# A change to a kernel

A Trainium2 kernel in Tile for eight cores. Each change is traced through the code before it is run; then its result is given, and at the end why.

## The inputs

From the reference program:

~~~python
kernel_name = 'mk_rec_standalone_d1_rec_r8_a6d737'
~~~

The reference program's inputs, by name, type and shape, before any split over the cores:

~~~text
r_x: bfloat16 [1024, 50, 300]
r_label_embedding: bfloat16 [1024, 200, 300]
L0_rec_w1: bfloat16 [300, 8]
L0_rec_b1: bfloat16 [8]
L0_rec_w2: bfloat16 [8, 1]
L0_rec_w3: bfloat16 [300, 8]
L0_rec_b3: bfloat16 [8]
L0_rec_w4: bfloat16 [8, 1]
L0_rec_w5: bfloat16 [600, 300]
L0_rec_b5: bfloat16 [300]
L0_rec_w6: bfloat16 [300, 300]
L0_rec_b6: bfloat16 [300]
L0_rec_w7: bfloat16 [44850, 300]
L0_rec_b7: bfloat16 [300]
L0_rec_w8: bfloat16 [600, 300]
L0_rec_b8: bfloat16 [300]
L0_rec_v: bfloat16 [300, 4]
~~~

## The kernel

This version passes the check below.

~~~python
import numpy as np
import ml_dtypes
import concourse.bass as bass
from concourse import mybir
from concourse.masks import make_identity
dt = mybir.dt
BF = dt.bfloat16
F32 = dt.float32
OP = mybir.AluOpType
AF = mybir.ActivationFunctionType
AX = mybir.AxisListType
S8 = ("core_a", "core_b", "hbm")
GROUPS = [list(range(8))]
E = 300
T, R = 6, 8
PAD = -4294967295.0
SPLIT = [(3, 12), (3, 12)] + [(3, 12)] * 3 + [(4, 9), (5, 6), (6, 6)]
PIECES = ((0, 3), (3, 6), (6, 8))
QC = ((0, 1), (2, 3))
def input_shard_spec():
    return {"r_x": (S8, None, None), "r_label_embedding": (S8, None, None)}
def _tables():
    blocks = []
    for jb in range(38):
        lo, hi = 1 + R * jb, min(R * jb + R, 299)
        j0 = min(lo, 292)
        for ib in range(50):
            i0 = T * ib
            if i0 >= hi:
                continue
            blocks.append((i0, j0, lo, hi))
    assert len(blocks) <= 1024
    idx = np.zeros((8, 128, 4 + T), np.int32)
    msk = np.zeros((8, 128, T, R), np.float32)
    for n in range(1024):
        c, p = n % 8, n // 8
        i0, j0, lo, hi = blocks[n] if n < len(blocks) else (0, 1, 1, 0)
        idx[c, p, 0], idx[c, p, 1], idx[c, p, 8], idx[c, p, 9] = i0, j0, E + i0, E + j0
        for a in range(T):
            i = i0 + a
            idx[c, p, 2 + a] = i * (599 - i) // 2 + j0 - i - 1
            for t in range(R):
                j = j0 + t
                if lo <= j <= hi and i < j:
                    msk[c, p, a, t] = 1.0
    assert idx.min() >= 0 and idx[:, :, 2:8].max() + R <= 44850
    return idx, msk
def kernel(tc, ins, outs):
    nc = tc.nc
    x, lab, w7 = ins["r_x"], ins["r_label_embedding"], ins["L0_rec_w7"]
    W = {k: ins["L0_rec_" + k] for k in ("w1", "b1", "w2", "w3", "b3", "w4", "w5", "b5", "w6", "b6", "b7", "w8", "b8", "v")}
    idx_np, msk_np = _tables()
    idx_d = nc.inline_tensor(idx_np, name="pair_idx")
    msk_d = nc.inline_tensor(msk_np, name="pair_msk")
    cst = np.zeros((128, 128 + 128), np.float32)
    for p in range(128):
        cst[p, (p % 16) * 8:(p % 16) * 8 + 8] = 1.0
        cst[p, 128 + (p % 8) * 16 + p // 8] = 1.0
    cst_d = nc.inline_tensor(cst.astype(ml_dtypes.bfloat16), name="sel_cst")
    bm_np = np.zeros((100, 6), np.float32)
    bm_np[:50, 0] = 1.0
    bm_np[50:, 1] = 1.0
    for k in range(2):
        for h in range(2):
            bm_np[16 * (k + 1) * h:16 * (k + 1) * (h + 1), 2 + 2 * k + h] = 1.0
    bm_d = nc.inline_tensor(bm_np, name="half_msk")
    hdr = [nc.dram_tensor(f"h_all{q}", [len(QC[q]), E, 256], BF) for q in range(2)]
    with (
        tc.sbuf_pool(name="const", bufs=1) as cp,
        tc.sbuf_pool(name="work", bufs=2) as wk,
        tc.psum_pool(name="ps", bufs=1) as pp,
    ):
        mine = [cp.tile([16, hi - lo, 200], BF, name=f"mine{lo}") for lo, hi in PIECES]
        every = [nc.dram_tensor(f"res_all{lo}", [8, hi - lo, 16, 200], BF) for lo, hi in PIECES]
        frs = [cp.tile([128, E], BF, name=f"fr{s}") for s in range(8)]
        with (
            tc.collective(
                replica_groups=GROUPS,
                shared_outs=[h[:, :, :] for h in hdr] + [f[:] for f in frs] + [e[:, :, :, :] for e in every],
                sems=11 + len(PIECES),
            ) as cc,
        ):
            _body(tc, nc, cc, cp, wk, pp, x, lab, w7, W, idx_d, msk_d, cst_d, bm_d, hdr, mine, every, frs, outs)
def _body(tc, nc, cc, cp, wk, pp, x, lab, w7, W, idx_d, msk_d, cst_d, bm_d, hdr, mine, every, frs, outs):
    V, A, G, P, SP = nc.vector, nc.scalar, nc.gpsimd, nc.tensor, nc.sync
    big = lambda nm: wk.tile([128, 25, E], BF, name=nm, tag="big", bufs=4)
    def psum(shape, dtype, nm, tag="mm", bufs=3):
        return pp.tile(shape, dtype, name=nm, tag=tag, bufs=bufs)
    xq = []
    def load_x(q, parts):
        xt = big(f"xt{q}")[0:100, 0:16, :]
        for lo, hi in parts:
            d = SP.dma_start(out=xt[:, lo:hi, :], in_=x[32 * q + 2 * lo:32 * q + 2 * hi].rearrange("(g t) n e -> (t n) g e", t=2))
        xq.append(xt)
        return d
    w13 = cp.tile([100, 2, 3, 8], BF, name="w13")
    w24 = cp.tile([128, 2, 8], BF, name="w24")
    b13 = cp.tile([64, 2, 8], BF, name="b13")
    it = cp.tile([128, 4 + T], dt.int32, name="it")
    row = lambda k: W[k].rearrange("t o -> (t o)")[None, :].to_broadcast([128, 8]) if len(W[k].shape) == 2 else W[k][None, :].to_broadcast([128, 8])
    with nc.allow_non_contiguous_dma(reason="small weights"):
        for h, a in enumerate(("w1", "w3")):
            A.dma_start(out=w13[:, h], in_=W[a][:, :].rearrange("(c p) t -> p c t", p=100))
        A.dma_start(out=w24[:, 0], in_=row("w2"))
        load_x(0, ((0, 8), (8, 16)))
        SP.dma_start(out=w24[:, 1], in_=row("w4"))
        load_x(1, ((0, 16),))
        pid = G.partition_id()
        G.dma_start(out=it[:], in_=idx_d[bass.ds(pid, 1), :, :].rearrange("a p n -> (a p) n"))
        for h in range(2):
            for k, a in enumerate((("b1", "w2"), ("b3", "w4"))[h]):
                G.dma_start(out=b13[32 * h:32 * h + 32, k], in_=row(a)[0:32])
    bm = cp.tile([100, 6], F32, name="bm")
    SP.dma_start(out=bm[:], in_=bm_d[:, :])
    w5 = cp.tile([100, 6 * E + 28], BF, name="w5")
    SP.dma_start(out=w5[:, 0:6 * E].rearrange("p (c e) -> p c e", c=6), in_=W["w5"][:, :].rearrange("(c p) e -> p c e", p=100))
    load_x(2, ((0, 16),))
    br = cp.tile([9, 100], BF, name="br")
    for k, b in enumerate(("b5", "b6", "b7")):
        SP.dma_start(out=br[3 * k:3 * k + 3, :], in_=W[b][:].rearrange("(c e) -> c e", c=3))
    load_x(3, ((0, 16),))
    mk = cp.tile([128, T, R], F32, name="mk")
    pid2 = SP.partition_id()
    SP.dma_start(out=mk[:], in_=msk_d[bass.ds(pid2, 1), :, :, :].rearrange("a p n m -> (a p) n m"))
    cs = cp.tile([128, 256], BF, name="cs")
    SP.dma_start(out=cs[:], in_=cst_d[:, :])
    b8 = cp.tile([1, E], BF, name="b8")
    SP.dma_start(out=b8[:], in_=W["b8"][:].rearrange("(o e) -> o e", o=1))
    sel = cs[:, 0:128]
    gat = cs[:, 128:256].rearrange("p (g b) -> p g b", g=8)
    w6 = cp.tile([100, 3, E], BF, name="w6")
    w8 = cp.tile([100, 6, E], BF, name="w8")
    lts = []
    st = {}
    def load_label(s_, gate):
        lt = big(f"lt{s_}")
        for lo, hi in ((0, 13), (13, 25)):
            d = SP.dma_start(out=lt[:, lo:hi, :], in_=lab[16 * s_:16 * (s_ + 1), :, :].rearrange("b (g k) u -> (b g) k u", g=8)[:, lo:hi, :])
            if lo == 0:
                tc.add_manual_dep(d.ins, gate.ins.name, mybir.DependencyInfo(mybir.DependencyClass.Sync, mybir.DependencyReason.DATA), reason="keep the DMA queues short for the exchanges")
        lts.append(lt)
    with tc.manual_schedule():
        warm = cp.tile([128, 256], BF, name="warm")
        V.memset(warm[:], 0.0)
        ones = cp.tile([1, 128], BF, name="ones")
        V.memset(ones[:], 1.0)
        ident = cp.tile([128, 128], BF, name="ident")
        make_identity(nc, ident[:])
        idf = cp.tile([100, 100], F32, name="idf")
        make_identity(nc, idf[:])
        V.memset(w5[:, 6 * E:], 0.0)
        base = cp.tile([128, E], BF, name="base")
        V.memset(base[:], 0.0)
        bTb = cp.tile([100, 3], BF, name="bTb")
        xTs = [cp.tile([100, 828], BF, name=f"xT{k}") for k in range(6)]
        for xT in xTs:
            V.memset(xT[:, 800:], 0.0)
        tl = cp.tile([1, 8], F32, name="tl")
        A.activation(tl[:], ones[0:1, 0:8], AF.Exp)
        scb = psum([128, 64, 2, 2], F32, "scb", "res", 1)
        scs = scb[:]
        pw_ = psum([128, 256], F32, "pwarm", "acc", 2)
        def busy(n):
            for _ in range(n):
                P.matmul(pw_[:], lhsT=warm[:, 0:128], rhs=warm[:, 0:256], start=True, stop=True)
        busy(18)
        def mask_ops(q):
            Q = q // 2
            nf = len(QC[Q])
            xu = xq[q].bitcast(dt.uint16)
            if q == QC[Q][0]:
                st["am", Q] = wk.tile([100, 32], F32, name="am")
                st.setdefault(("zz", Q), None)
                if st["zz", Q] is None:
                    st["zz", Q] = wk.tile([100, 2, 64], F32, name="zz")
            am, zz = st["am", Q], st["zz", Q]
            mm = wk.tile([100, 16, 284], dt.uint16, name="mm", tag="prod")
            flat = mm[:].rearrange("p g n -> p (g n)")
            m1, m2, m3, m4 = [flat[:, 16 * o:16 * (o + n)].rearrange("p (g n) -> p g n", g=16) for o, n in ((0, 150), (150, 76), (226, 38), (264, 20))]
            m1h = [lambda e, g=g: e.tensor_tensor(out=m1[:, g], in0=xu[:, g, 0:150], in1=xu[:, g, 150:300], op=OP.bitwise_or) for g in (slice(0, 8), slice(8, 16))]
            if q != 2:
                m1h[1](G)
            if q == 3:
                m1h[0](G)
            yield
            if q < 3:
                m1h[0](V)
            if q == 2:
                yield
            if q == 2:
                m1h[1](V)
                yield
            V.tensor_tensor(out=m2, in0=m1[:, :, 0:76], in1=m1[:, :, 74:150], op=OP.bitwise_or)
            yield
            V.tensor_tensor(out=m3, in0=m2[:, :, 0:38], in1=m2[:, :, 38:76], op=OP.bitwise_or)
            yield
            V.tensor_tensor(out=m4, in0=m3[:, :, 0:20], in1=m3[:, :, 18:38], op=OP.bitwise_or)
            yield
            V.tensor_scalar(m4, m4, 0x7FFF, None, op0=OP.bitwise_and)
            yield
            o = 16 * (q - QC[Q][0])
            V.tensor_reduce(out=am[:, o:o + 16], in_=m4, axis=AX.X, op=OP.max)
            yield
            if q == QC[Q][-1]:
                n = 16 * nf
                V.tensor_scalar(zz[:, 1, 0:2 * n].rearrange("p (h g) -> p h g", h=2), am[:, None, 0:n].to_broadcast([100, 2, n]), 0.0, PAD, op0=OP.is_equal, op1=OP.mult)
            yield
        def step(gen, n=1):
            for _ in range(n):
                next(gen, None)
        pbds = [cp.tile([100, 4, 144 * len(QC[q])], BF, name=f"pbd{q}") for q in range(2)]
        ms = [mask_ops(q) for q in range(4)]
        for q in range(2):
            V.memset(pbds[q][:], 0.0)
        step(ms[0], 1)
        step(ms[1], 1)
        vi = cp.tile([128, T * 4], BF, name="vi")
        vj = cp.tile([128, R * 4], BF, name="vj")
        off = lambda k: bass.IndirectOffsetOnAxis(ap=it[:, k:k + 1], axis=0)
        G.indirect_dma_start(out=vi[:], out_offset=None, in_=W["v"][:, :], in_offset=off(0))
        G.indirect_dma_start(out=vj[:], out_offset=None, in_=W["v"][:, :], in_offset=off(1))
        wt = [cp.tile([128, R, E], BF, name=f"wt{a}") for a in range(T)]
        def load_w7(a):
            st["w7", a] = G.indirect_dma_start(out=wt[a][:].rearrange("p r e -> p (r e)"), out_offset=None, in_=w7[:, :], in_offset=off(2 + a))
        for a in range(4):
            load_w7(a)
        gp = cp.tile([128, T, R, 4], F32, name="gp")
        sela = cp.tile([128, 128, 8], BF, name="sela")
        gg = cp.tile([128, T, R], F32, name="gg")
        def pair_tables():
            vj4 = vj[:].rearrange("p (r c) -> p r c", c=4)
            for a in range(T):
                G.tensor_tensor(out=gp[:, a], in0=vj4, in1=vi[:, None, a * 4:(a + 1) * 4].to_broadcast([128, R, 4]), op=OP.mult)
        def make_sela():
            st["sela"] = G.tensor_copy(sela[:], ident[:, :, None].to_broadcast([128, 128, 8]))
        def pair_g():
            V.tensor_reduce(out=gg[:], in_=gp[:], axis=AX.X, op=OP.add)
            V.tensor_tensor(out=gg[:], in0=gg[:], in1=mk[:], op=OP.mult)
        todo = {0: [], 1: [], 2: []}
        for a_ in range(T):
            for t_ in range(R):
                todo[2 if (a_, t_) in ((4, 5), (5, 1), (5, 5)) else 1 if t_ in (3, 4, 6) or (a_, t_) == (4, 1) else 0].append((a_, t_))
        def scale(eng, n):
            for _ in range(min(n, len(todo[eng]))):
                a, t = todo[eng].pop(0)
                o, sc = wt[a][:, t, :], gg[:, a, t:t + 1]
                if eng == 2:
                    G.tensor_scalar(o, o, sc, None, op0=OP.mult)
                elif eng == 1:
                    A.activation(o, o, AF.Copy, scale=sc)
                else:
                    V.tensor_scalar(o, o, sc, None, op0=OP.mult)
        wab = cp.tile([100, 3, 2, 2], BF, name="wab")
        bz = cp.tile([64, 1], F32, name="bz")
        bT = cp.tile([100, 9], F32, name="bT")
        def score_weights():
            wp = cp.tile([100, 3, 2, 8], F32, name="wp")
            ws = cp.tile([100, 3, 2], F32, name="ws")
            V.tensor_tensor(out=wp[:], in0=w13[:].rearrange("p h c t -> p c h t"), in1=w24[0:100, None].to_broadcast([100, 3, 2, 8]), op=OP.mult)
            V.tensor_reduce(out=ws[:], in_=wp[:], axis=AX.X, op=OP.add)
            V.tensor_copy(wab[:, :, :, 0], ws[:])
            V.tensor_tensor(out=wab[:, :, :, 1], in0=ws[:], in1=wab[:, :, :, 0], op=OP.subtract)
        def score_bias():
            bp = cp.tile([64, 8], F32, name="bp")
            V.tensor_tensor_reduce(out=bp[:], in0=b13[:, 0], in1=b13[:, 1], scale=1.0, scalar=0.0, op0=OP.mult, op1=OP.add, accum_out=bz[:])
        def bias_T():
            pbt = psum([100, 9], BF, "pbt")
            P.transpose(pbt[:], br[:], ident[0:9, 0:9])
            V.tensor_copy(bT[:], pbt[:])
            V.tensor_copy(bTb[:], pbt[:, 6:9])
        def tr(u, cs_=range(3)):
            q, hf = u // 2, u % 2
            for c in cs_:
                pt = psum([100, 8, 100], BF, "pt", *(("acc", 2) if c == 1 else ("tp", 2)))
                if c == 2:
                    busy(2)
                for g in range(8):
                    P.transpose(pt[:, g, :], xq[q][:, 8 * hf + g, c * 100:(c + 1) * 100], ident[0:100, 0:100])
                xT = xTs[3 * hf + c][:, 0:800].rearrange("p (g m) -> p g m", g=8)
                if c == 1 and u not in (2, 3):
                    V.tensor_copy(xT, pt[:])
                else:
                    A.copy(xT, pt[:])
        def score(u):
            for g in range(8):
                for c in range(3):
                    P.matmul(scs[:, 8 * u + g], lhsT=xTs[3 * (u % 2) + c][:, g * 100:g * 100 + 128], rhs=wab[:, c].rearrange("p h l -> p (h l)"), start=(c == 0), stop=(c == 2), skip_group_check=True)
        def zsum(Q):
            n = 16 * len(QC[Q])
            if ("zz", Q) not in st:
                st["zz", Q] = wk.tile([100, 2, 64], F32, name="zz")
            V.tensor_reduce(out=st["zz", Q][:, 0, 0:2 * n].rearrange("p (h g) -> p g h", h=2), in_=scs[0:100, 16 * QC[Q][0]:16 * QC[Q][0] + n], axis=AX.X, op=OP.add)
        def z0(Q):
            nf = len(QC[Q])
            n = 32 * nf
            zz = st["zz", Q]
            zt = psum([64, 2, 100], F32, "zt")
            for k in range(2):
                P.transpose(zt[0:n, k, :], zz[:, k, 0:n], idf[:])
            s = wk.tile([64, 100], F32, name="s")
            A.activation(s[0:n], zt[0:n, 0, :], AF.Exp, bias=bz[0:n])
            st["s", Q] = s, zt
        def z1(Q):
            n = 32 * len(QC[Q])
            s, zt = st["s", Q]
            s2 = wk.tile([64, 2, 50], F32, name="s2")
            nm = wk.tile([64, 2], F32, name="nm")
            for t in range(2):
                V.tensor_tensor_reduce(out=s2[0:n, t], in0=zt[0:n, 1, 50 * t:50 * t + 50], in1=s[0:n, 50 * t:50 * t + 50], scale=-1.0, scalar=3.0e38, op0=OP.add, op1=OP.min, accum_out=nm[0:n, t:t + 1])
            pe = wk.tile([64, 2, 50], F32, name="pe")
            sm = wk.tile([64, 2], F32, name="sm")
            for t in range(2):
                A.activation(pe[0:n, t, :], s2[0:n, t], AF.Exp, scale=-1.0, bias=nm[0:n, t:t + 1], accum_out=sm[0:n, t:t + 1])
            st["pe", Q] = pe, sm
        def z2(Q):
            n = 32 * len(QC[Q])
            pe, sm = st["pe", Q]
            rs = wk.tile([64, 2], F32, name="rs")
            V.reciprocal(rs[0:n], sm[0:n])
            pb = wk.tile([64, 2, 50], BF, name="pb")
            V.tensor_tensor(out=pb[0:n], in0=pe[0:n], in1=rs[0:n, :, None].to_broadcast([n, 2, 50]), op=OP.mult)
            st["pb", Q] = pb
        def z3(Q):
            nf = len(QC[Q])
            n = 32 * nf
            pb = st["pb", Q]
            ptr = psum([100, 64], BF, "ptr")
            P.transpose(ptr[:, 0:n], pb[0:n].rearrange("p t n -> p (t n)"), ident[0:n, 0:n])
            pv = pbds[Q][:].rearrange("p j (i x) -> p j i x", x=36)
            for t in range(2):
                V.tensor_scalar(pv[:, :, :, 2 * t:2 * t + 2], ptr[:, 0:n].rearrange("p (h j i) -> p j i h", h=2, j=4), bm[:, t:t + 1], None, op0=OP.mult)
        def pool_q(Q):
            ni = 4 * len(QC[Q])
            pq = psum([128, E], F32, "pq")
            for i in range(ni):
                for j in range(4):
                    g = ni * j + i
                    P.matmul(pq[32 * j:32 * j + 32, :], lhsT=pbds[Q][:, j, 32 * i:32 * i + 32], rhs=xq[QC[Q][g // 16]][:, g % 16, :], start=(i == 0), stop=(i == ni - 1), tile_position=(0, 32 * j), skip_group_check=True)
            qs = wk.tile([128, E], BF, name="qs")
            A.copy(qs[:], pq[:])
            st["qs", Q] = qs
        def q_tr(Q):
            nf = len(QC[Q])
            qs = st["qs", Q]
            pt = psum([100, 3, 128], BF, "qt")
            for c in range(3):
                P.transpose(pt[:, c, :], qs[:, c * 100:(c + 1) * 100], ident[:])
            qT = wk.tile([100, 2, 3, 64], BF, name="qT")
            pv = pt[:].rearrange("p c (j y h) -> p h c j y", j=4, h=2)
            for h in range(2):
                V.tensor_copy(qT[:, h, :, 0:32 * nf].rearrange("p c (j y) -> p c j y", j=4), pv[:, h, :, :, 0:8 * nf])
            st["qT", Q] = qT
        hTs = [cp.tile([100, 3, 64], BF, name=f"hT{h}") for h in range(2)]
        def dense_h(Q, mid=lambda: None):
            dense_mm(Q)
            dense_out(Q, mid)
        def dense_mm(Q):
            n = 32 * len(QC[Q])
            qT = st["qT", Q]
            ph = st["ph", Q] = psum([128, 3, 64], F32, "ph")
            for c in range(3):
                for k in range(6):
                    P.matmul(ph[:, c, 0:n], lhsT=w5[:, k * E + c * 100:k * E + c * 100 + 128], rhs=qT[:, k // 3, k % 3, 0:n], start=(k == 0), stop=(k == 5))
        def dense_out(Q, mid=lambda: None):
            nf = len(QC[Q])
            n = 32 * nf
            ph = st["ph", Q]
            hq = cp.tile([100, nf, 3, 32], BF, name=f"hq{Q}")
            V.tensor_tensor(out=hq[:].rearrange("p f c b -> p c f b"), in0=ph[0:100, :, 0:n].rearrange("p c (f b) -> p c f b", f=nf), in1=bT[:, 0:3, None, None].to_broadcast([100, 3, nf, 32]), op=OP.add)
            inc = cc.remote_dma_broadcast_einops(hdr[Q][:, :, :].rearrange("f (c p) (r b) -> f c p r b", c=3, r=8), hq[:], remote_sem=cc.sems[Q], repeat="R p f c b -> S f c p R b")
            mid()
            cc.wait_inc(cc.sems[Q], inc, acquire=[hdr[Q][:, :, :]])
            st["hq", Q] = hq
            if Q == 0:
                h_copy(Q)
        def h_copy(Q):
            nf = len(QC[Q])
            n = 32 * nf
            A.copy(hTs[Q][:, :, 0:n].rearrange("p c (f b) -> p f c b", f=nf), st["hq", Q][:])
        hab = {}
        def expand(k):
            src = hdr[k // 2][:, :, :].rearrange("f e n -> (f e) n")
            ha = cp.tile([128, T, 256], BF, name=f"ha{k}")
            hb = cp.tile([128, R, 256], BF, name=f"hb{k}")
            o = (8, 9) if k % 2 else (0, 1)
            st["ha", k] = G.indirect_dma_start(out=ha[:].rearrange("p t b -> p (t b)"), out_offset=None, in_=src, in_offset=off(o[0]))
            st["hb", k] = G.indirect_dma_start(out=hb[:].rearrange("p t b -> p (t b)"), out_offset=None, in_=src, in_offset=off(o[1]))
            hab[k] = ha, hb
        xas = {}
        def make_xa(s_, a):
            q, hf = s_ // 2, s_ % 2
            ha, hb = hab[q]
            xa = wk.tile([128, R, 128], BF, name="xa", bufs=8)
            bv = hb[:].rearrange("p t (r f b) -> p t r f b", r=8, f=2)[:, :, :, hf, :]
            av = ha[:].rearrange("p t (r f b) -> p t r f b", r=8, f=2)[:, :, :, hf, :]
            V.tensor_tensor(out=xa[:].rearrange("p t (r b) -> p t r b", r=8), in0=bv, in1=av[:, a:a + 1].to_broadcast([128, R, 8, 16]), op=OP.mult)
            xas[s_, a] = xa
        tr(0)
        score_weights()
        tr(1)
        step(ms[0], 2)
        score(0)
        tr(2)
        step(ms[0], 5)
        score(1)
        tr(3)
        step(ms[1], 2)
        score(2)
        tr(4, (0,))
        step(ms[1], 5)
        score(3)
        zsum(0)
        tr(4, (2,))
        busy(6)
        step(ms[2], 1)
        score_bias()
        z0(0)
        z1(0)
        tr(4, (1,))
        tr(5, (0,))
        z2(0)
        step(ms[2], 1)
        busy(6)
        z3(0)
        bias_T()
        step(ms[2], 1)
        tr(5, (1,))
        pool_q(0)
        step(ms[2], 2)
        score(4)
        q_tr(0)
        step(ms[2], 2)
        tr(5, (2,))
        pair_tables()
        step(ms[3], 1)
        dense_mm(0)
        dense_out(0)
        step(ms[2], 2)
        score(5)
        expand(0)
        for a in range(4, T):
            load_w7(a)
        expand(1)
        tr(6, (0, 1))
        pair_g()
        tr(6, (2,))
        scale(0, 5)
        tr(7, (0,))
        scale(1, 1)
        score(6)
        scale(0, 5)
        busy(2)
        tr(7, (1, 2))
        scale(1, 2)
        scale(0, 5)
        busy(2)
        score(7)
        scale(1, 6)
        scale(2, 3)
        busy(12)
        scale(0, 5)
        make_xa(0, 0)
        def cross_mm(s_, a):
            if a == 0:
                st["pf", s_] = psum([128, E], F32, "pf", "acc", 2)
            for t in range(R):
                st["cm", s_, a] = P.matmul(st["pf", s_][:], lhsT=xas[s_, a][:, t, :], rhs=wt[a][:, t, :], start=(a == 0 and t == 0), stop=(a == T - 1 and t == R - 1))
        def send_f(s_):
            fs = wk.tile([128, E], BF, name="fs")
            A.copy(fs[:], st["pf", s_][:])
            sem = cc.sems[3 + s_]
            inc = cc.remote_dma_broadcast_einops(frs[s_][:], fs[:], remote_sem=sem, rearrange="R (S b) e -> S (R b) e")
            cc.wait_inc(sem, inc, acquire=[frs[s_][:]])
        def base_bias():
            pbo = psum([1, E], F32, "pbo")
            for c in range(3):
                P.matmul(pbo[:], lhsT=bTb[:, c:c + 1], rhs=w8[:, 3 + c, :], start=(c == 0), stop=(c == 2))
            bo = cp.tile([1, E], BF, name="bo")
            V.tensor_tensor(out=bo[:], in0=pbo[:], in1=b8[:], op=OP.add)
            st["bo"] = bo
        def make_base(h):
            f6 = cp.tile([100, 3, 64], BF, name=f"f6{h}")
            pf6 = psum([100, 3, 64], F32, "pf6")
            for c in range(3):
                for k in range(3):
                    P.matmul(pf6[:, c, :], lhsT=w6[:, k, c * 100:(c + 1) * 100], rhs=hTs[h][:, k, :], start=(k == 0), stop=(k == 2))
            V.tensor_tensor(out=f6[:], in0=pf6[:], in1=bT[:, 3:6, None].to_broadcast([100, 3, 64]), op=OP.add)
            st["f6", h] = f6
        def make_base2(h):
            f6 = st["f6", h]
            pbt_ = psum([128, E], F32, "pbase")
            pb = pbt_[64 * h:64 * h + 64, :]
            kw = dict(tile_position=(0, 64 * h), skip_group_check=True)
            for c in range(3):
                P.matmul(pb, lhsT=f6[:, c, :], rhs=w8[:, c, :], start=(c == 0), stop=False, **kw)
            P.matmul(pb, lhsT=ones[:, 0:64], rhs=st["bo"][:], start=False, stop=True, **kw)
            A.copy(base[64 * h:64 * h + 64], pb)
        def out8_a(s_):
            pT = psum([100, 3, 128], F32, "pT")
            for c in range(3):
                P.matmul(pT[:, c, :], lhsT=frs[s_][:, c * 100:(c + 1) * 100], rhs=sel, start=True, stop=True)
            f7 = wk.tile([100, 3, 128], BF, name="f7")
            st["f7i", s_] = A.copy(f7[:], pT[:])
            st["f7", s_] = f7
        def out8_b(s_):
            f7 = st["f7", s_]
            po = psum([128, E], F32, "po")
            P.matmul(po[:], lhsT=sela[:, 16 * s_:16 * s_ + 16, :].rearrange("p b g -> p (b g)"), rhs=base[:], start=True, stop=False)
            for c in range(3):
                P.matmul(po[:], lhsT=f7[:, c, :], rhs=w8[:, 3 + c, :], start=False, stop=(c == 2))
            ob = wk.tile([128, E], BF, name="ob")
            A.copy(ob[:], po[:])
            st["ob", s_] = ob
            st["rr", s_] = wk.tile([128, 25], F32, name="rr", bufs=4)
            st["prod", s_] = wk.tile([128, 16, E], BF, name="prod", tag="prod")
        def lab_pool(s_, lo, hi):
            lt, ob, prod = lts[s_], st["ob", s_], st["prod", s_]
            NA, NP = SPLIT[s_]
            ks = list(range(NA, NA + NP, 2))
            if hi < 9:
                ks = ks[:len(ks) // 2]
            elif lo:
                ks = ks[len(ks) // 2:]
            for k in ks:
                n = min(2, NA + NP - k)
                st["lp", s_, lo] = G.tensor_tensor(out=prod[:, k:k + n, :], in0=lt[:, k:k + n, :], in1=ob[:, None, :].to_broadcast([128, n, E]), op=OP.mult)
        def lab_mul(s_):
            lt, ob, prod = lts[s_], st["ob", s_], st["prod", s_]
            NA = SPLIT[s_][0]
            V.tensor_tensor(out=prod[:, 0:NA, :], in0=lt[:, 0:NA, :], in1=ob[:, None, :].to_broadcast([128, NA, E]), op=OP.mult)
        def lab_ttr(s_, lo, hi):
            lt, ob, rr = lts[s_], st["ob", s_], st["rr", s_]
            for k in range(max(25 - hi, sum(SPLIT[s_])), 25 - lo):
                junk = wk.tile([128, E], BF, name="junk")
                V.tensor_tensor_reduce(out=junk[:], in0=lt[:, k, :], in1=ob[:], scale=1.0, scalar=0.0, op0=OP.mult, op1=OP.add, accum_out=rr[:, k:k + 1])
        def lab_acc(s_, lo, hi):
            prod, rr = st["prod", s_], st["rr", s_]
            for k in range(lo, min(hi, sum(SPLIT[s_]))):
                junk2 = wk.tile([128, E], BF, name="junk2")
                A.activation(junk2[:], prod[:, k, :], AF.Copy, accum_out=rr[:, k:k + 1])
        def fold_v(s_, lo, hi):
            lt, ob = lts[s_], st["ob", s_]
            V.tensor_tensor(out=lt[:, lo:hi, :], in0=lt[:, lo:hi, :], in1=ob[:, None, :].to_broadcast([128, hi - lo, E]), op=OP.mult)
        def fold_g(s_, lo, hi):
            lt, ob = lts[s_], st["ob", s_]
            for k in range(lo, hi, 2):
                n = min(2, hi - k)
                G.tensor_tensor(out=lt[:, k:k + n, :], in0=lt[:, k:k + n, :], in1=ob[:, None, :].to_broadcast([128, n, E]), op=OP.mult)
        def fold_p(s_, lo, hi, w=15):
            lt = lts[s_]
            pz = psum([128, hi - lo, w], F32, "pz", "tp", 2)
            for c in range(0, E, w):
                P.matmul(pz[:], lhsT=ident[:], rhs=lt[:, lo:hi, c:c + w], start=(c == 0), stop=(c + w == E))
            return pz
        def fold_r(s_, lo, hi, pz):
            with nc.allow_low_precision("rounded once, as the other results are"):
                V.tensor_reduce(out=st["rr", s_][:, lo:hi], in_=pz[:], axis=AX.X, op=OP.add)
        def fold_a(s_, lo, hi):
            lt, rr = lts[s_], st["rr", s_]
            for k in range(lo, hi):
                junk2 = wk.tile([128, E], BF, name="junk2")
                A.activation(junk2[:], lt[:, k, :], AF.Copy, accum_out=rr[:, k:k + 1])
        def fold_t(s_, lo, hi):
            lt, ob, rr = lts[s_], st["ob", s_], st["rr", s_]
            for k in range(lo, hi):
                junk = wk.tile([128, E], BF, name="junk")
                V.tensor_tensor_reduce(out=junk[:], in0=lt[:, k, :], in1=ob[:], scale=1.0, scalar=0.0, op0=OP.mult, op1=OP.add, accum_out=rr[:, k:k + 1])
        def fin_a(s_):
            rb = wk.tile([128, 25], BF, name="rb")
            V.tensor_copy(rb[:], st["rr", s_][:])
            st["rb", s_] = rb
        def fin_b(s_):
            rb = st["rb", s_]
            pres = psum([16, 200], F32, "pres", "res", 1)
            st["pres", s_] = pres
            for g in range(8):
                P.matmul(pres[:, g * 25:(g + 1) * 25], lhsT=gat[:, g, :], rhs=rb[:], start=True, stop=True)
        def fin_c(s_):
            pres = st["pres", s_]
            for i, (lo, hi) in enumerate(PIECES):
                if lo <= s_ < hi:
                    A.copy(mine[i][:, s_ - lo, :], pres[:])
                if s_ == hi - 1:
                    sem = cc.sems[11 + i]
                    inc = cc.remote_dma_broadcast_einops(every[i][:, :, :, :], mine[i][:], remote_sem=sem, repeat="R p s f -> S R s p f")
                    cc.wait_inc(sem, inc, acquire=[every[i][:, :, :, :]])
                    SP.dma_start(out=outs[0][:, :].rearrange("(r s p) k -> r s (p k)", p=16, s=8)[:, lo:hi, :], in_=every[i][:, :, :, :].rearrange("r s p k -> r s (p k)"))
        make_xa(0, 1)
        hooks = {}
        for w_, k in ((w6, "w6"), (w8, "w8")):
            d = SP.dma_start(out=w_[:], in_=W[k][:, :].rearrange("(c p) e -> p c e", p=100))
            tc.add_manual_dep(d.ins, st["ha", 0].ins.name, mybir.DependencyInfo(mybir.DependencyClass.Sync, mybir.DependencyReason.DATA), reason="behind the first exchange")
        def hook(s_, a):
            def add(fn):
                hooks[s_, a] = fn
            return add
        @hook(0, 0)
        def _():
            scale(1, 3)
            make_xa(0, 2)
            make_xa(0, 3)
        @hook(0, 1)
        def _():
            scale(0, 3)
            scale(1, 4)
            make_xa(0, 4)
        @hook(0, 2)
        def _():
            scale(0, 3)
            scale(1, 3)
            make_xa(0, 5)
            load_label(0, st["ha", 1])
        @hook(0, 3)
        def _():
            step(ms[3], 8)
            zsum(1)
        @hook(0, 4)
        def _():
            base_bias()
        @hook(0, 5)
        def _():
            z0(1)
        @hook(1, 0)
        def _():
            z1(1)
            z2(1)
            make_base(0)
        @hook(1, 1)
        def _():
            z3(1)
            make_base2(0)
        @hook(1, 2)
        def _():
            pool_q(1)
        @hook(1, 3)
        def _():
            q_tr(1)
        @hook(1, 4)
        def _():
            dense_h(1)
        @hook(2, 2)
        def _():
            h_copy(1)
        @hook(3, 0)
        def _():
            make_base(1)
        @hook(4, 0)
        def _():
            make_base2(1)
        for s_ in range(8):
            nx = s_ + 1 < 8
            for a in range(T):
                cross_mm(s_, a)
                hooks.get((s_, a), lambda: None)()
                if a == 0:
                    if s_ >= 3:
                        fin_a(s_ - 3)
                    if s_ >= 2:
                        lab_ttr(s_ - 2, 6, 25)
                        lab_acc(s_ - 2, 4, 9)
                if a == 3 and s_ >= 3:
                    fin_b(s_ - 3)
                if nx and s_ == 0:
                    if a == 4:
                        make_xa(1, 0)
                    if a == 5:
                        for k in range(1, 4):
                            make_xa(1, k)
                elif s_ == 1 and a == 0:
                    make_xa(1, 4)
                    make_xa(1, 5)
                if s_ == 3:
                    if a >= 2 and a < 5:
                        make_xa(4, 2 * a - 4)
                        make_xa(4, 2 * a - 3)
                elif nx and a < 4 and s_ > 0:
                    for k in ((0, 1), (2,), (3,), (4,))[a]:
                        make_xa(s_ + 1, k)
                if a == 2 and s_ >= 1:
                    out8_a(s_ - 1)
                    if s_ >= 2:
                        load_label(s_, st["cm", s_, 1] if s_ != 3 else st["hb", 2])
                    if s_ >= 2:
                        lab_acc(s_ - 2, 9, 11)
                if a == 3 and s_ >= 1:
                    out8_b(s_ - 1)
                    if s_ >= 2:
                        lab_acc(s_ - 2, 11, 16)
                    if nx:
                        lab_mul(s_ - 1)
                        lab_pool(s_ - 1, 0, 3)
                        lab_ttr(s_ - 1, 0, 1)
                    else:
                        fold_v(6, 0, 5)
                        fold_v(6, 5, 10)
                        fold_v(6, 10, 15)
                        fold_g(6, 19, 25)
                        fold_t(6, 15, 19)
                if a == 4 and s_ >= 3:
                    fin_c(s_ - 3)
                if a == 4 and nx and s_ > 0 and s_ != 3:
                    make_xa(s_ + 1, 5)
                if a == 4 and s_ >= 1:
                    if nx:
                        lab_ttr(s_ - 1, 1, 6)
                    else:
                        fold_a(6, 0, 2)
            send_f(s_)
            if s_ == 0:
                make_sela()
                load_label(1, st["sela"])
            else:
                if s_ in (2, 3):
                    expand(s_)
                if nx:
                    lab_acc(s_ - 1, 0, 4)
                    lab_pool(s_ - 1, 3, 9)
        fin_a(5)
        pv_ = psum([128, 256], F32, "pv_", "acc", 2)
        def busy2(n):
            for _ in range(n):
                P.matmul(pv_[:], lhsT=warm[:, 0:128], rhs=warm[:, 0:256], start=True, stop=True)
        pz = fold_p(6, 5, 10)
        pz5 = fold_p(6, 10, 15)
        fold_a(6, 2, 5)
        out8_a(7)
        pz6 = fold_p(6, 19, 23)
        busy2(1)
        out8_b(7)
        fold_r(6, 5, 10, pz)
        fold_r(6, 10, 15, pz5)
        fin_b(5)
        fin_c(5)
        fold_a(6, 23, 25)
        fold_r(6, 19, 23, pz6)
        fold_v(7, 0, 5)
        fold_g(7, 20, 25)
        busy2(4)
        fold_v(7, 5, 8)
        z0_ = fold_p(7, 0, 5)
        fin_a(6)
        fold_a(7, 5, 8)
        fold_v(7, 8, 15)
        fin_b(6)
        fold_a(7, 20, 22)
        busy2(2)
        z1_ = fold_p(7, 8, 15)
        fold_v(7, 15, 20)
        fold_r(7, 0, 5, z0_)
        z2_ = fold_p(7, 22, 25)
        fold_r(7, 8, 15, z1_)
        z3_ = fold_p(7, 15, 20)
        fold_r(7, 22, 25, z2_)
        fold_r(7, 15, 20, z3_)
        fin_c(6)
        fin_a(7)
        fin_b(7)
        fin_c(7)
~~~

## The check

Each version is built for the chip and then run in the instruction-level simulator with its race detector on. The run must end, and the outputs must be finite and agree with the reference within bounds. A version can fail by a data race, a semaphore race, a deadlock, NaN or inf, wrong values, a read of memory that it has not written, or a refusal by the build. The simulator fills memory that was never written with NaN and refuses most reads of bytes that still belong to an earlier tile. Tile gives a tile its slot at its first write; tiles of one tag take their slots in the order in which the code first writes them, while other ready work may be reordered; a deadlock over slots is found when the kernel is built.

## Change 1, to the kernel above

~~~diff
--- before.py
+++ after.py
@@ -16,7 +16,7 @@
 PAD = -4294967295.0
 SPLIT = [(3, 12), (3, 12)] + [(3, 12)] * 3 + [(4, 9), (5, 6), (6, 6)]
 PIECES = ((0, 3), (3, 6), (6, 8))
-QC = ((0, 1), (2, 3))
+QC = ((0,), (1,), (2, 3))
 def input_shard_spec():
     return {"r_x": (S8, None, None), "r_label_embedding": (S8, None, None)}
 def _tables():
@@ -64,7 +64,7 @@
         for h in range(2):
             bm_np[16 * (k + 1) * h:16 * (k + 1) * (h + 1), 2 + 2 * k + h] = 1.0
     bm_d = nc.inline_tensor(bm_np, name="half_msk")
-    hdr = [nc.dram_tensor(f"h_all{q}", [len(QC[q]), E, 256], BF) for q in range(2)]
+    hdr = [nc.dram_tensor(f"h_all{q}", [len(QC[q]), E, 256], BF) for q in range(3)]
     with (
         tc.sbuf_pool(name="const", bufs=1) as cp,
         tc.sbuf_pool(name="work", bufs=2) as wk,
@@ -96,6 +96,7 @@
     w13 = cp.tile([100, 2, 3, 8], BF, name="w13")
     w24 = cp.tile([128, 2, 8], BF, name="w24")
     b13 = cp.tile([64, 2, 8], BF, name="b13")
+    b13s = cp.tile([32, 2, 8], BF, name="b13s")
     it = cp.tile([128, 4 + T], dt.int32, name="it")
     row = lambda k: W[k].rearrange("t o -> (t o)")[None, :].to_broadcast([128, 8]) if len(W[k].shape) == 2 else W[k][None, :].to_broadcast([128, 8])
     with nc.allow_non_contiguous_dma(reason="small weights"):
@@ -105,6 +106,9 @@
         load_x(0, ((0, 8), (8, 16)))
         SP.dma_start(out=w24[:, 1], in_=row("w4"))
         load_x(1, ((0, 16),))
+        for h in range(2):
+            for k, a in enumerate((("b1", "w2"), ("b3", "w4"))[h]):
+                SP.dma_start(out=b13s[16 * h:16 * h + 16, k], in_=row(a)[0:16])
         pid = G.partition_id()
         G.dma_start(out=it[:], in_=idx_d[bass.ds(pid, 1), :, :].rearrange("a p n -> (a p) n"))
         for h in range(2):
@@ -165,7 +169,7 @@
                 P.matmul(pw_[:], lhsT=warm[:, 0:128], rhs=warm[:, 0:256], start=True, stop=True)
         busy(18)
         def mask_ops(q):
-            Q = q // 2
+            Q = min(q, 2)
             nf = len(QC[Q])
             xu = xq[q].bitcast(dt.uint16)
             if q == QC[Q][0]:
@@ -178,19 +182,15 @@
             flat = mm[:].rearrange("p g n -> p (g n)")
             m1, m2, m3, m4 = [flat[:, 16 * o:16 * (o + n)].rearrange("p (g n) -> p g n", g=16) for o, n in ((0, 150), (150, 76), (226, 38), (264, 20))]
             m1h = [lambda e, g=g: e.tensor_tensor(out=m1[:, g], in0=xu[:, g, 0:150], in1=xu[:, g, 150:300], op=OP.bitwise_or) for g in (slice(0, 8), slice(8, 16))]
-            if q != 2:
-                m1h[1](G)
-            if q == 3:
+            m1h[1](G)
+            if q > 0:
                 m1h[0](G)
-            yield
-            if q < 3:
+                yield
+            else:
+                yield
                 m1h[0](V)
-            if q == 2:
                 yield
-            if q == 2:
-                m1h[1](V)
-                yield
-            V.tensor_tensor(out=m2, in0=m1[:, :, 0:76], in1=m1[:, :, 74:150], op=OP.bitwise_or)
+            (G if q > 0 else V).tensor_tensor(out=m2, in0=m1[:, :, 0:76], in1=m1[:, :, 74:150], op=OP.bitwise_or)
             yield
             V.tensor_tensor(out=m3, in0=m2[:, :, 0:38], in1=m2[:, :, 38:76], op=OP.bitwise_or)
             yield
@@ -208,9 +208,9 @@
         def step(gen, n=1):
             for _ in range(n):
                 next(gen, None)
-        pbds = [cp.tile([100, 4, 144 * len(QC[q])], BF, name=f"pbd{q}") for q in range(2)]
+        pbds = [cp.tile([100, 4, 144 * len(QC[q])], BF, name=f"pbd{q}") for q in range(3)]
         ms = [mask_ops(q) for q in range(4)]
-        for q in range(2):
+        for q in range(3):
             V.memset(pbds[q][:], 0.0)
         step(ms[0], 1)
         step(ms[1], 1)
@@ -222,8 +222,9 @@
         wt = [cp.tile([128, R, E], BF, name=f"wt{a}") for a in range(T)]
         def load_w7(a):
             st["w7", a] = G.indirect_dma_start(out=wt[a][:].rearrange("p r e -> p (r e)"), out_offset=None, in_=w7[:, :], in_offset=off(2 + a))
-        for a in range(4):
+        for a in range(2):
             load_w7(a)
+        step(ms[1], 1)
         gp = cp.tile([128, T, R, 4], F32, name="gp")
         sela = cp.tile([128, 128, 8], BF, name="sela")
         gg = cp.tile([128, T, R], F32, name="gg")
@@ -239,7 +240,7 @@
         todo = {0: [], 1: [], 2: []}
         for a_ in range(T):
             for t_ in range(R):
-                todo[2 if (a_, t_) in ((4, 5), (5, 1), (5, 5)) else 1 if t_ in (3, 4, 6) or (a_, t_) == (4, 1) else 0].append((a_, t_))
+                todo[1 if t_ in (3, 4, 6) or (a_, t_) in ((2, 1), (3, 1), (3, 5), (4, 1), (4, 5), (5, 1), (5, 5)) else 0].append((a_, t_))
         def scale(eng, n):
             for _ in range(min(n, len(todo[eng]))):
                 a, t = todo[eng].pop(0)
@@ -252,6 +253,7 @@
                     V.tensor_scalar(o, o, sc, None, op0=OP.mult)
         wab = cp.tile([100, 3, 2, 2], BF, name="wab")
         bz = cp.tile([64, 1], F32, name="bz")
+        bzs = cp.tile([32, 1], F32, name="bzs")
         bT = cp.tile([100, 9], F32, name="bT")
         def score_weights():
             wp = cp.tile([100, 3, 2, 8], F32, name="wp")
@@ -261,6 +263,9 @@
             V.tensor_copy(wab[:, :, :, 0], ws[:])
             V.tensor_tensor(out=wab[:, :, :, 1], in0=ws[:], in1=wab[:, :, :, 0], op=OP.subtract)
         def score_bias():
+            bps = cp.tile([32, 8], F32, name="bps")
+            V.tensor_tensor_reduce(out=bps[:], in0=b13s[:, 0], in1=b13s[:, 1], scale=1.0, scalar=0.0, op0=OP.mult, op1=OP.add, accum_out=bzs[:])
+        def score_bias2():
             bp = cp.tile([64, 8], F32, name="bp")
             V.tensor_tensor_reduce(out=bp[:], in0=b13[:, 0], in1=b13[:, 1], scale=1.0, scalar=0.0, op0=OP.mult, op1=OP.add, accum_out=bz[:])
         def bias_T():
@@ -272,12 +277,12 @@
             q, hf = u // 2, u % 2
             for c in cs_:
                 pt = psum([100, 8, 100], BF, "pt", *(("acc", 2) if c == 1 else ("tp", 2)))
-                if c == 2:
+                if c == 2 and u < 2:
                     busy(2)
                 for g in range(8):
                     P.transpose(pt[:, g, :], xq[q][:, 8 * hf + g, c * 100:(c + 1) * 100], ident[0:100, 0:100])
                 xT = xTs[3 * hf + c][:, 0:800].rearrange("p (g m) -> p g m", g=8)
-                if c == 1 and u not in (2, 3):
+                if c == 1:
                     V.tensor_copy(xT, pt[:])
                 else:
                     A.copy(xT, pt[:])
@@ -298,7 +303,7 @@
             for k in range(2):
                 P.transpose(zt[0:n, k, :], zz[:, k, 0:n], idf[:])
             s = wk.tile([64, 100], F32, name="s")
-            A.activation(s[0:n], zt[0:n, 0, :], AF.Exp, bias=bz[0:n])
+            A.activation(s[0:n], zt[0:n, 0, :], AF.Exp, bias=(bz if Q == 2 else bzs)[0:n])
             st["s", Q] = s, zt
         def z1(Q):
             n = 32 * len(QC[Q])
@@ -371,18 +376,17 @@
             mid()
             cc.wait_inc(cc.sems[Q], inc, acquire=[hdr[Q][:, :, :]])
             st["hq", Q] = hq
-            if Q == 0:
-                h_copy(Q)
         def h_copy(Q):
             nf = len(QC[Q])
             n = 32 * nf
-            A.copy(hTs[Q][:, :, 0:n].rearrange("p c (f b) -> p f c b", f=nf), st["hq", Q][:])
+            o = 32 * (QC[Q][0] % 2)
+            A.copy(hTs[QC[Q][0] // 2][:, :, o:o + n].rearrange("p c (f b) -> p f c b", f=nf), st["hq", Q][:])
         hab = {}
         def expand(k):
-            src = hdr[k // 2][:, :, :].rearrange("f e n -> (f e) n")
+            src = hdr[min(k, 2)][:, :, :].rearrange("f e n -> (f e) n")
             ha = cp.tile([128, T, 256], BF, name=f"ha{k}")
             hb = cp.tile([128, R, 256], BF, name=f"hb{k}")
-            o = (8, 9) if k % 2 else (0, 1)
+            o = (8, 9) if k == 3 else (0, 1)
             st["ha", k] = G.indirect_dma_start(out=ha[:].rearrange("p t b -> p (t b)"), out_offset=None, in_=src, in_offset=off(o[0]))
             st["hb", k] = G.indirect_dma_start(out=hb[:].rearrange("p t b -> p (t b)"), out_offset=None, in_=src, in_offset=off(o[1]))
             hab[k] = ha, hb
@@ -397,69 +401,71 @@
             xas[s_, a] = xa
         tr(0)
         score_weights()
+        pair_tables()
         tr(1)
         step(ms[0], 2)
         score(0)
-        tr(2)
-        step(ms[0], 5)
+        tr(2, (0, 1))
+        step(ms[0], 2)
         score(1)
-        tr(3)
-        step(ms[1], 2)
-        score(2)
-        tr(4, (0,))
-        step(ms[1], 5)
-        score(3)
+        tr(2, (2,))
+        step(ms[0], 1)
+        tr(3, (0, 1))
+        step(ms[0], 2)
         zsum(0)
-        tr(4, (2,))
-        busy(6)
-        step(ms[2], 1)
         score_bias()
         z0(0)
+        score(2)
         z1(0)
-        tr(4, (1,))
+        tr(3, (2,))
+        tr(4, (0, 1))
+        z2(0)
+        z3(0)
+        score(3)
+        pool_q(0)
+        bias_T()
+        tr(4, (2,))
         tr(5, (0,))
-        z2(0)
-        step(ms[2], 1)
-        busy(6)
-        z3(0)
-        bias_T()
-        step(ms[2], 1)
-        tr(5, (1,))
-        pool_q(0)
-        step(ms[2], 2)
+        q_tr(0)
         score(4)
-        q_tr(0)
-        step(ms[2], 2)
-        tr(5, (2,))
-        pair_tables()
-        step(ms[3], 1)
+        step(ms[1], 2)
         dense_mm(0)
         dense_out(0)
-        step(ms[2], 2)
+        load_w7(2)
+        expand(0)
+        for a in range(3, T):
+            load_w7(a)
+        tr(5, (1,))
+        step(ms[1], 3)
+        zsum(1)
+        tr(5, (2,))
+        z0(1)
+        pair_g()
+        tr(6, (0,))
+        z1(1)
         score(5)
-        expand(0)
-        for a in range(4, T):
-            load_w7(a)
+        scale(0, 3)
+        z2(1)
+        tr(6, (1,))
+        scale(1, 1)
+        z3(1)
+        tr(6, (2,))
+        scale(0, 2)
+        pool_q(1)
+        tr(7, (0,))
+        score(6)
+        q_tr(1)
+        scale(1, 2)
+        tr(7, (1, 2))
+        scale(0, 4)
+        dense_mm(1)
+        dense_out(1)
+        scale(1, 3)
+        make_xa(0, 0)
+        scale(0, 1)
+        score(7)
         expand(1)
-        tr(6, (0, 1))
-        pair_g()
-        tr(6, (2,))
-        scale(0, 5)
-        tr(7, (0,))
-        scale(1, 1)
-        score(6)
-        scale(0, 5)
-        busy(2)
-        tr(7, (1, 2))
-        scale(1, 2)
-        scale(0, 5)
-        busy(2)
-        score(7)
-        scale(1, 6)
-        scale(2, 3)
-        busy(12)
-        scale(0, 5)
-        make_xa(0, 0)
+        busy(8)
         def cross_mm(s_, a):
             if a == 0:
                 st["pf", s_] = psum([128, E], F32, "pf", "acc", 2)
@@ -596,53 +602,62 @@
             return add
         @hook(0, 0)
         def _():
-            scale(1, 3)
+            scale(0, 4)
+            scale(1, 4)
+            step(ms[2], 2)
             make_xa(0, 2)
+        @hook(0, 1)
+        def _():
+            scale(0, 3)
+            scale(1, 5)
             make_xa(0, 3)
-        @hook(0, 1)
+        @hook(0, 2)
         def _():
             scale(0, 3)
-            scale(1, 4)
+            scale(1, 5)
             make_xa(0, 4)
-        @hook(0, 2)
-        def _():
-            scale(0, 3)
-            scale(1, 3)
-            make_xa(0, 5)
             load_label(0, st["ha", 1])
         @hook(0, 3)
         def _():
+            scale(0, 3)
+            scale(1, 5)
+            make_xa(0, 5)
+            h_copy(0)
+            h_copy(1)
+        @hook(0, 4)
+        def _():
+            zsum(2)
+        @hook(0, 5)
+        def _():
+            base_bias()
+            step(ms[2], 5)
+            step(ms[3], 2)
+        @hook(1, 0)
+        def _():
             step(ms[3], 8)
-            zsum(1)
-        @hook(0, 4)
-        def _():
-            base_bias()
-        @hook(0, 5)
-        def _():
-            z0(1)
-        @hook(1, 0)
-        def _():
-            z1(1)
-            z2(1)
+            score_bias2()
+            z0(2)
             make_base(0)
         @hook(1, 1)
         def _():
-            z3(1)
+            z1(2)
+            z2(2)
             make_base2(0)
         @hook(1, 2)
         def _():
-            pool_q(1)
-        @hook(1, 3)
-        def _():
-            q_tr(1)
+            z3(2)
         @hook(1, 4)
         def _():
-            dense_h(1)
-        @hook(2, 2)
-        def _():
-            h_copy(1)
+            pool_q(2)
+        @hook(1, 5)
+        def _():
+            q_tr(2)
+        @hook(2, 1)
+        def _():
+            dense_h(2)
         @hook(3, 0)
         def _():
+            h_copy(2)
             make_base(1)
         @hook(4, 0)
         def _():
~~~

### Trace

1. Hunks in order.
   - `QC` goes from two exchanges to three: (0,), (1,), (2,3). `hdr` becomes three DRAM tensors, of 1, 1 and 2 × 300 × 256.
   - `b13s` [32,2,8] is new, filled by four SP DMAs.
   - `mask_ops`: `Q = min(q, 2)`. For q>0, both m1 halves and m2 go to GpSimd.
   - `pbds`: three tiles. `load_w7` is split 2 / 1 / 3, and `step(ms[1], 1)` is added.
   - `todo` drops GpSimd and gives Scalar more pairs.
   - `bzs`, `bps`, `score_bias2`: the bias is split by size.
   - `tr`: fewer `busy`, and every c==1 copy on Vector.
   - `h_copy` takes a column offset. `expand` takes `hdr[min(k, 2)]` and new offset columns.
   - The prologue order and the hooks (0,0) to (3,0) are rewritten.

2. Semaphores. `dense_out` uses `cc.sems[Q]`, Q = 0, 1, 2. `send_f` uses `cc.sems[3 + s_]`, 3 to 10. The pieces use 11 to 13, and `sems=11 + len(PIECES)` is 14. Does the third exchange collide with one of these? Index 2 has no other user, so no wait can be met by a different increment. `shared_outs` is built from `hdr`, so all three tensors are listed.

3. Gathers. k=0 reads hdr[0], k=1 reads hdr[1], both with columns 0, 1. k=2 reads hdr[2] with 0, 1, and k=3 with 8, 9, which are E+i0 and E+j0. hdr[0] has only 300 rows: i0 ≤ 294 with 6 rows ends at 300, and j0 ≤ 292 with 8 rows ends at 300. In hdr[2] the limit is 600. In bounds.

4. Shapes with nf=1.
   - `zsum(1)`: n=16, `scs` 16:32, written by score(2) and score(3).
   - `z0`: 32 rows, row = 16h+g. `b13s[16 * h:16 * h + 16, k]` gives b1·w2 to rows 0–15 and b3·w4 to rows 16–31. That matches; with the 64-row `bz`, rows 16–31 would have held the wrong half.
   - `z3`: pbd width 144 = 4·36, and ptr's 32 columns split as h2 j4 i4. `pool_q`: ni=4, window i is 32i:32i+32 (last 96:128), and block i sits at local column 4i, so blocks i±1 stay outside. g = 4j+i ≤ 15, so only quarter QC[Q][0] is indexed.
   - `q_tr`: y<8, and batch = 8j+2i+t = 2g+t. Correct.
   - `dense_out`: ph[0:100,:,0:32] with f=1; hq is [100,1,3,32].

5. Mask generators.
   - q=0 yields after m1 on GpSimd, m1 on Vector, m2, m3, m4, and, max, final: 8. The steps are 1+2+2+1+2 = 8, finished before `zsum(0)` and `z0(0)`.
   - q=1 yields 7; the steps are 1+1+2+3 = 7, before `z0(1)`.
   - q=2 gets 2+5 = 7. q=3 gets 2+8, which covers 7, in hook (1,0) before `z0(2)`.
   - Is `zz[:, 1]` for Q=2 written before z0(2) transposes it? The q=3 final writes 64 columns just before. `am` columns 0:16 come from q=2 in hook (0,5), 16:32 from q=3. Closed.

6. GpSimd operands. m2 is an SBUF uint16 `bitwise_or`, the same operation that half m1 already ran there, and PSUM is not touched. m1 to m2 stay on their own partitions, and Tile places the waits.

7. Tag "prod", 2 slots: mm0, mm1, mm2 (hook 0,0), mm3 (hook 0,5), prod0 (s=1, a=3). mm2 needs mm0 finished: its last read is in the prologue. mm3 needs mm1: finished before `zsum(1)`. prod0 needs mm2: finished in hook (0,5). prod1 needs mm3: finished in (1,0). No cycle. The third am, zz, s, pe, pb, qs and qT each wait only for first ones whose readers are written earlier.

8. Transposed x: two sets, xTs[0..2] and xTs[3..5].
   - tr(2) follows score(0). tr(3,(0,1)) follows score(1). score(2) follows tr(2,(2,)).
   - tr(4,(0,1)) follows score(2). score(3) follows tr(3,(2,)). tr(5,(0,)) follows score(3). score(4) follows tr(4,(2,)).
   - tr(6,(0,)) follows score(4). score(5) follows tr(5,(2,)). tr(7,(0,)) follows score(5). score(6) follows tr(6,(2,)), and score(7) follows tr(7,(1,2)).
   Each set is complete before it is read, and is read before it is overwritten.

9. PSUM. mm 3 + res 1 + acc 2 + tp 2 is eight banks, unchanged.
   - Could "mm" lock? Prologue order is zt0, ptr0, pq0, pbt, qt, ph, then zt1, ptr1, pq1, qt, ph. Later: pbo, zt2, pf6, then in (1,1) z1(2) reads zt2 before pbase is written; pbase needs only pbo's slot. Closed.
   - "acc": pw_ is held until `busy(8)`. The c==1 tiles turn in the other slot, each released by its Vector copy. pf0 comes after that.
   - `scb` keeps its bank until `zsum(2)` in hook (0,4); `pres` first needs it at s=3. Score groups in one bank use start on c==0 each; every group finishes before the next starts, so the cleared bits cost nothing, since the Trainium skill's PSUM page says bits are cleared and not data.

10. Scales. Scalar's list per a: 3,3,4,5,5,5 = 25. Vector's: 5,5,4,3,3,3 = 23. The sum is 48. Prologue Vector: 3+2+4+1 = 10; Scalar: 1+2+3 = 6. So a=0 and 1 are done before cross_mm(0,0). Hook (0,0) adds 4 and 4 (a=2), (0,1) 3 and 5 (a=3), (0,2) a=4, (0,3) a=5. Each lands before cross_mm(0,a). All six `load_w7` and `pair_g` precede the first `scale`. `pair_tables`, now early, follows the gathers of vi and vj.

11. xa and labels. xa(0,0), xa(0,1), then 2 to 5 in hooks 0 to 3, each before its cross_mm. `make_xa(2, ...)` at s=1 uses hab[1], made in the prologue. dense_h(2) is at (2,1); expand(2) comes after send_f(2), make_xa(4,…) at s=3, and the gate `st["hb", 2]` is read at s=3, a=2. lt2 takes an x slot: xt2's last reader is pool_q(2) at (1,4), before load_label(2) at s=2, a=2. Closed.

12. h_copy: Q=0 fills hTs[0] 0:32, Q=1 gives o=32 and fills 32:64, both in (0,3) before make_base(0) in (1,0). Q=2 fills hTs[1] 0:64 in (3,0), just before make_base(1). `hq` lives in the const pool under three names. make_base2(1) at (4,0) precedes out8_b(4) at s=5.

13. Space. pbds: 1152+1152+2304 = 4608 bytes, as before. hq: 192+192+384 = 768, as before. New: b13s, bzs, bps at 32 bytes each, 96. Per partition, roughly: big 60032, prod 19200, xa 16384, other work tiles 14208, const about 99616 before the 96: 209440, with the 96 209536. The Trainium skill's SBUF page leaves about 208 KiB, 212992. It fits with about 3.4 KiB.

14. New DMAs. `b13s` is bf16 loaded on SP from `row(a)[0:16]`, the same source and dtype as b13's, with no cast beyond what SP's w24 load does. Starting at partition 16 concerns a DMA only; the reduction reads partitions 0:32. Who writes b13s before score_bias? These four DMAs, under that name.

15. Weighing. No fault was found. The riskiest new access is the gather of `hdr[1]` with un-offset indices; it closes at `o = (8, 9) if k == 3 else (0, 1)` against the 300-row tensor. What stays unseen is how the broadcast helper treats a dimension of size 1. The forecast is that the version passes.

Verdict before the run: it passes the check (chance of passing: 88 in 100).

### Result

The version passed the check.

## Why change 1 passed

A near version deadlocked:

~~~text
concourse.bass_interp.DeadlockException: Deadlock detected!
Tile pt_940 (needed by I-941, InstMatmult from kernel.py::273) is waiting for a slot of tag 'acc' of pool 'ps' (bufs=2); all of that tag's slots are held by pf_865, pwarm_194.
If the tiles on a line above must be live at the same time, raise bufs= for their tag or give some of them another tag.
Core 0, ins I-942, InstMatmult from kernel.py::273 deadlocked waiting for instruction I-941, InstMatmult from kernel.py::273 to start in instruction I-942
Core 0, ins I-943, InstMatmult from kernel.py::273 deadlocked waiting for instruction I-942, InstMatmult from kernel.py::273 to start in instruction I-943
[cut]
~~~

From that version to this one (the hunks that bear on the fault; 9 others are left out):

~~~diff
--- before.py
+++ after.py
@@ -268,10 +278,10 @@
             for c in cs_:
                 pt = psum([100, 8, 100], BF, "pt", *(("acc", 2) if c == 1 else ("tp", 2)))
-                if c == 2:
+                if c == 2 and u < 2:
                     busy(2)
                 for g in range(8):
                     P.transpose(pt[:, g, :], xq[q][:, 8 * hf + g, c * 100:(c + 1) * 100], ident[0:100, 0:100])
                 xT = xTs[3 * hf + c][:, 0:800].rearrange("p (g m) -> p g m", g=8)
-                if c == 1 and u not in (2, 3, 6, 7):
+                if c == 1:
                     V.tensor_copy(xT, pt[:])
                 else:
@@ -402,60 +410,61 @@
         score(1)
         tr(2, (2,))
-        step(ms[0], 3)
+        step(ms[0], 1)
+        tr(3, (0, 1))
+        step(ms[0], 2)
         zsum(0)
-        step(ms[2], 1)
         score_bias()
         z0(0)
-        tr(3, (0,))
-        step(ms[1], 1)
+        score(2)
         z1(0)
-        step(ms[1], 1)
-        tr(3, (1,))
+        tr(3, (2,))
+        tr(4, (0, 1))
         z2(0)
-        busy(2)
-        step(ms[1], 1)
         z3(0)
+        score(3)
+        pool_q(0)
         bias_T()
-        score(2)
-        step(ms[1], 1)
-        pool_q(0)
-        tr(3, (2,))
+        tr(4, (2,))
+        tr(5, (0,))
+        q_tr(0)
+        score(4)
         step(ms[1], 2)
-        q_tr(0)
-        score(3)
-        step(ms[1], 1)
         dense_mm(0)
         dense_out(0)
         load_w7(2)
         expand(0)
+        for a in range(3, T):
+            load_w7(a)
+        tr(5, (1,))
+        step(ms[1], 3)
         zsum(1)
-        tr(4, (0,))
+        tr(5, (2,))
         z0(1)
-        tr(4, (1, 2))
         pair_g()
+        tr(6, (0,))
         z1(1)
-        tr(5, (0,))
+        score(5)
+        scale(0, 3)
+        z2(1)
+        tr(6, (1,))
+        scale(1, 1)
+        z3(1)
+        tr(6, (2,))
         scale(0, 2)
-        z2(1)
-        scale(0, 3)
-        tr(5, (1,))
-        z3(1)
+        pool_q(1)
+        tr(7, (0,))
+        score(6)
+        q_tr(1)
         scale(1, 2)
-        score(4)
-        pool_q(1)
-        tr(5, (2,))
-        scale(0, 5)
-        q_tr(1)
-        score(5)
-        scale(1, 1)
+        tr(7, (1, 2))
+        scale(0, 4)
         dense_mm(1)
         dense_out(1)
-        for a in range(3, T):
-            load_w7(a)
+        scale(1, 3)
+        make_xa(0, 0)
+        scale(0, 1)
+        score(7)
         expand(1)
-        scale(1, 3)
-        tr(6)
         busy(8)
-        make_xa(0, 0)
         def cross_mm(s_, a):
             if a == 0:
@@ -594,38 +603,38 @@
         @hook(0, 0)
         def _():
-            scale(0, 5)
+            scale(0, 4)
             scale(1, 4)
-            scale(2, 3)
+            step(ms[2], 2)
             make_xa(0, 2)
         @hook(0, 1)
         def _():
-            score(6)
-            scale(0, 5)
-            scale(1, 3)
+            scale(0, 3)
+            scale(1, 5)
             make_xa(0, 3)
-            tr(7, (0, 1))
         @hook(0, 2)
         def _():
             scale(0, 3)
-            scale(1, 4)
+            scale(1, 5)
             make_xa(0, 4)
-            tr(7, (2,))
             load_label(0, st["ha", 1])
         @hook(0, 3)
         def _():
             scale(0, 3)
-            scale(1, 3)
+            scale(1, 5)
             make_xa(0, 5)
-            score(7)
+            h_copy(0)
+            h_copy(1)
         @hook(0, 4)
         def _():
-            step(ms[2], 8)
+            zsum(2)
+        @hook(0, 5)
+        def _():
             base_bias()
-        @hook(0, 5)
+            step(ms[2], 5)
+            step(ms[3], 2)
+        @hook(1, 0)
         def _():
             step(ms[3], 8)
-            zsum(2)
-        @hook(1, 0)
-        def _():
+            score_bias2()
             z0(2)
             make_base(0)
~~~

The place that could most easily break is tag `acc`, with two slots for `pwarm`, `pf`, every c==1 `pt` and, after the main loop, `pv_`. By the rule that the check states, a tile needs a free slot at its first write; a holder gives its slot up only after its last use, as the code places it.

In the near version, hook (0,1) called `tr(7, (0, 1))` while `pf_865` held one slot until `send_f(0)`. `pwarm_194` held the other: hook (0,2) still called `tr(7, (2,))`, which under `if c == 2:` ran `busy(2)` on it. `pt_940` therefore waited on `pwarm_194`, whose last write came later in the Tensor engine's order, and on `pf_865`, whose later cross products also came after. The message names these two holders; that the `busy(2)` keeps pwarm alive is read from the code.

This version has two guards. `if c == 2 and u < 2:` keeps every `tr` from u=2 on away from pwarm, so that even in the near version's order the prologue's `busy(8)` would be its last use. `tr(7, (1, 2))` and `score(7)` now precede `cross_mm(0, 0)`, so the last c==1 `pt` takes its slot before any `pf` exists. Either guard alone would probably remove this cycle (not run). The three-way split of `QC` stays consistent through `min(q, 2)`, `hdr[min(k, 2)]`, `bzs` and the column offset in `h_copy`.

On a chip. No chip run of this version is shown, and a pass in the simulator leaves that open.

The trace in hindsight. The forecast was right. Step 9 decided it: "pw_ is held until `busy(8)`" and "pf0 comes after that" are exactly what the near version lacked. Step 9 does not quote `u < 2`; in this version's order the first holds even without it, because every `tr` is written before `busy(8)`. 

Recounted: 8 yields for q=0 and 7 for the others; 25 + 23 = 48 scalings; 10 and 6 in the prologue. Step 13's terms add to 209536, leaving 3456 bytes, but its const total is an estimate. Step 15 ranked the gather of `hdr[1]` above the slot order, which was the nearer danger. The result settles its doubt about a size-1 dimension in the broadcast helper, for the simulator only.

To carry over. When transposes, warm-up matmuls and a long-lived accumulator share a two-slot PSUM tag and work is moved across the accumulator's start, find the last use of each holder in code order, including uses hidden inside helpers such as `busy` within `tr`.
